# A change to a kernel

A Trainium2 kernel in raw Bass for eight cores. Each change is traced through the code before it is run; then its result is given, and at the end why.

## The inputs

From the reference program:

~~~python
kernel_name = 'mk_seq_postln_d2_jaxref_r8_812db2'
~~~

The reference program's inputs, by name, type and shape, before any split over the cores:

~~~text
L0_attn_x: float32 [4, 512, 512]
L0_attn_wq: float32 [512, 4096]
L0_attn_wk: float32 [512, 1024]
L0_attn_wv: float32 [512, 1024]
L0_attn_wo: float32 [4096, 512]
L0_ffn_w12: float32 [1024, 512]
L0_ffn_b12: float32 [1024]
L0_ffn_w3: float32 [512, 512]
L0_ffn_b3: float32 [512]
L1_attn_w_attn: float32 [512, 1536]
L1_attn_b_attn: float32 [1536]
L1_attn_w_proj: float32 [512, 512]
L1_attn_b_proj: float32 [512]
L1_ffn_w12: float32 [1024, 512]
L1_ffn_b12: float32 [1024]
L1_ffn_w3: float32 [512, 512]
L1_ffn_b3: float32 [512]
~~~

## The kernel

This version passes the check below. Parts that the changes do not touch are left out, as marked.

~~~python
import numpy as np
import concourse.bass as bass
from concourse import mybir
from contextlib import ExitStack
P = 128
CORES = 8
BATCH, SEQ, HID = 4, 512, 512
SHARE = CORES // BATCH
TT = SEQ // P
HC = HID // P
GROUPS, QH, HD = 8, 4, 128
L0_SCALE = float(HD) ** -0.5
# ... lines 13 to 24 left out
LOADS = [("kv0", "kv0", 1024), ("q0", "q0", 2048), ("kv1", "kv1", 1024), ("q1", "q1", 2048), ("o0", "o0", 2048)]
for _g in range(2, GROUPS):
    LOADS += [(f"kv{_g}", f"kv{_g % 2}", 1024), (f"q{_g}", f"q{_g % 2}", 2048),
              (f"o{_g - 1}", f"o{(_g - 1) % 2}", 2048)]
LOADS += [("up0a", "q0", 2048), ("o7", "o1", 2048), ("up0b", "q1", 2048), ("down0", "o0", 2048),
          ("key1", "kv", 2048), ("value1", "o1", 2048), ("query1", "q0", 2048), ("up1a", "q1", 2048),
          ("proj1", "o0", 2048), ("up1b", "o1", 2048), ("down1", "kv", 2048)]
SLOPES = ((2.0 ** (-2.0 ** (-(np.log2(H1) - 3)))) ** np.arange(1, H1 + 1, dtype=np.float32)).astype(np.float32)
LOAD_NO = {name: m for m, (name, _, _) in enumerate(LOADS)}
EARLY = 2
FIRST_FILL, LN_FILL, SCORES_FILL, SOFTMAX_FILL = 20, 24, 12, 12
QUERY_FILL = 10
Q0_STAGE = ((0, 512), (1, 512), (0, 0), (1, 0))
SLOT = {name: slot for name, slot, _ in LOADS}
def build(nc, x, xT, weights, b12, b12_rows, battn, bias_rows, rope, mask0, rel, ident, headscale, out):
    f32, f32r, i32 = mybir.dt.float32, mybir.dt.float32r, mybir.dt.int32
    ALU, ACT = mybir.AluOpType, mybir.ActivationFunctionType
    ctx = ExitStack()
    with ctx:
        def sb(name, shape, dt=f32):
            return ctx.enter_context(nc.sbuf_tensor(name, shape, dt))
        def sem(name):
            return ctx.enter_context(nc.semaphore(name))
        stage = sb("stage", [P, 2, 1024])
        w_h = {s: sb(f"w{s}_h", [P, HC * 512], f32r) for s in ("q0", "q1", "o0", "o1", "kv")}
        w_l = {s: sb(f"w{s}_l", [P, HC * 512], f32r) for s in ("q0", "q1", "o0", "o1", "kv")}
        xn = sb("xn", [P, TT, HID])
        xT_h = sb("xT_h", [P, HC, SEQ], f32r)
        xT_l = sb("xT_l", [P, HC, SEQ], f32r)
        k_hl = sb("k_hl", [P, 2, 2, SEQ], f32r)
        q_hl = sb("q_hl", [P, 2, 2, SEQ], f32r)
        v_hl = sb("v_hl", [P, 2, 2, TT, P], f32r)
        with nc.sbuf_tensor("pT_hl", [P, 2, 2, 7 * P], f32r) as pT_hl:
            pass
        v_pad = sb("v_pad", [P, TT, HID // PR * 3 * D1])
        v_pad_rest = sb("v_pad_rest", [P, 2 * 2 * 7 * P - TT * HID // PR * 3 * D1])
        ring = sb("ring", [P, 4, 512])
        aT_h = sb("aT_h", [P, 4, SEQ], f32r)
        aT_l = sb("aT_l", [P, 4, SEQ], f32r)
        probs_all = sb("probs", [P, 2048])
        work = sb("work", [P, 5, 512])
        tables = sb("tables", [P, 3 * SEQ])
        rel_t = sb("rel_t", [P, ROW])
        ident_t = sb("ident_t", [P, P])
        zeros_t = sb("zeros_t", [P, P])
        headscale_t = sb("headscale_t", [P, CH, 2])
        bias_t = sb("bias_t", [P, HID])
        b12_t = sb("b12_t", [P, 8])
        hb12_t = sb("hb12_t", [P, 8])
        battn_t = sb("battn_t", [P, 8])
        negmax = sb("negmax", [P, 8])
        negmax1 = sb("negmax1", [P, 12])
        sums = sb("sums", [P, 8])
        recips = sb("recips", [P, 8])
        sums1 = sb("sums1", [P, 2, H1])
        recips1 = sb("recips1", [P, 2, H1])
        stats = sb("stats", [P, 2, 6])
        meanvar = sb("meanvar", [P, 2, 2])
        newton = sb("newton", [P, 3, 2])
        k_h, k_l = k_hl[:, 0], k_hl[:, 1]
        q_h, q_l = q_hl[:, 0], q_hl[:, 1]
        pT_h, pT_l = pT_hl[:, 0], pT_hl[:, 1]
        x_raw = probs_all[:, :].rearrange("p (c s) -> p c s", c=HC)
        probs = probs_all[:, 0:1024].rearrange("p (a i k) -> p a i k", a=2, k=P)
        pT_raw = ring[:, :, :].rearrange("p a k -> p (a k)").rearrange("p (a j d k) -> p a j d k", a=2, d=2, k=P)
        cos_t, sin_t = tables[:, 0:SEQ], tables[:, SEQ:2 * SEQ]
        masks_t = tables[:, 2 * SEQ:2 * SEQ + 3 * P]
        older_t, same_T, older_T = (masks_t[:, a:a + P] for a in (0, P, 2 * P))
        bv_row, q_raw = tables[:, 0:HID], tuple(tables[:, a:a + OWN] for a in (HID, HID + OWN))
        recip_rows = tables[:, HID + 2 * OWN:HID + 3 * OWN].rearrange("p (i h d) -> p i h d", i=2, d=D1)
        work_all = work[:, :, :].rearrange("p a k -> p (a k)")
        probs_ring = [probs_all[:, 512 * a:512 * a + 512] for a in range(4)] + [ring[:, a, :] for a in (0, 1)]
        pT_ring = [work[:, a, :] for a in range(4)] + [ring[:, a, :] for a in (2, 3)]
        recipT, out1T = work[:, 4, 0:OWN], work[:, 4, OWN:2 * OWN]
        brows = stage[:, 0, :].rearrange("p (s f) -> p s f", s=2)
        gates = probs_all[:, :].rearrange("p (i s f) -> p i s f", i=2, s=2)
        tanhs = work_all[:, 0:2 * HID].rearrange("p (i s f) -> p i s f", i=2, s=2)
        k1_h, k1_l = (b[:, :, :, :].rearrange("p l b k -> p (l b) k") for b in (k_hl, q_hl))
        q1_h = v_hl[:, :, :, :, :].rearrange("p l b (e t) d -> p (l b) e (t d)", e=2)
        q1_l = (aT_h, aT_l)
        bank = [ctx.enter_context(nc.psum_tensor(f"bank{i}", [P, 512], f32)) for i in range(8)]
        A, S, T, O = bank[0:2], bank[2:4], bank[4:6], bank[6:8]
        S_pair = [b[:, :].rearrange("p (i d k) -> p i d k", i=2, d=2) for b in S]
        SC = bank[2], bank[3], bank[0], bank[1]
        s_ident = sem("identity_loaded")
        s_zeros = sem("zeros_ready")
        s_rope = sem("rotary_loaded")
        s_mask = sem("mask_loaded")
        s_const = sem("constants_loaded")
        s_rel = sem("distances_loaded")
        s_hb = sem("halved_bias_ready")
        s_x = sem("x_loaded")
        s_xraw = [sem(f"x_transposed_loaded{c}") for c in range(HC)]
        s_x0_h = sem("x_transposed_high_done")
        s_x0 = sem("x_transposed_ready")
        s_stage = [sem(f"stage_full{i}") for i in range(2)]
        s_high = sem("weights_high_done")
        s_high0 = sem("first_weights_high_done")
        s_q0raw = [sem(f"first_query_weights_loaded{h}") for h in range(QH)]
        s_q0 = sem("first_head_query_weights_split")
        s_split = [sem(f"weights_split{i}") for i in range(2)]
        s_bias = sem("bias_row_loaded")
        s_bv = sem("value_bias_row_loaded")
        s_biased = sem("residual_biased")
        s_store = sem("out_stored")
        s_ln = sem("layernorm_done")
        s_tr = sem("xT_bank_full")
        s_tr_h = sem("xT_high_done")
        s_xT = sem("xT_ready")
        s_a = [sem(f"proj_bank_full{i}") for i in range(2)]
        s_a_free = [sem(f"proj_bank_free{i}") for i in range(2)]
        s_s = [sem(f"score_bank_full{i}") for i in range(2)]
        s_kv0 = sem("first_key_or_value_bank_full")
        s_k_free = sem("first_key_bank_free")
        s_t = [sem(f"transpose_bank_full{i}") for i in range(2)]
        s_o = [sem(f"out_bank_full{i}") for i in range(2)]
        s_o_free = [sem(f"out_bank_free{i}") for i in range(2)]
        s_swap = [sem(f"swapped{i}") for i in range(2)]
        s_swap_free = [sem(f"swapped_free{i}") for i in range(2)]
        s_rot = sem("rotated")
        s_rot_h = sem("rotated_high_done")
        s_k = sem("k_ready")
        s_q = sem("q_ready")
        s_vT = sem("vT_copied")
        s_v_h = sem("v_high_done")
        s_v = sem("v_ready")
        s_merged = sem("score_triangles_merged")
        s_masked = sem("scores_masked")
        s_exp = sem("exp_done")
        s_recip = sem("reciprocals_ready")
        s_p = sem("probs_ready")
        s_pT_raw = sem("pT_masked")
        s_pT_h = sem("pT_high_done")
        s_pT = sem("pT_ready")
        s_aT_h = sem("aT_high_done")
        s_aT = sem("aT_ready")
        s_wo_last = sem("last_out_bank_full")
        s_whole = sem("last_out_added")
        s_up = sem("ffn_up_bank_full")
        s_tanh = sem("ffn_tanh_done")
        s_g = sem("gated_done")
        s_g_h = sem("gated_high_done")
        s_gT = sem("gated_ready")
        s_down = sem("ffn_down_bank_full")
        s_added = sem("ffn_down_added")
        s1_own = sem("own_tokens_gathered")
        s1_vproj = sem("l1_value_bank_full")
        s1_v = sem("l1_values_ready")
        s1_kproj = sem("l1_key_bank_full")
        s1_kh = sem("l1_k_high_done")
        s1_k = sem("l1_k_ready")
        s1_qproj = sem("l1_query_bank_full")
        s1_qraw = sem("l1_q_copied")
        s1_qh = sem("l1_q_high_done")
        s1_q = sem("l1_q_ready")
        s1_s = sem("l1_scores_full")
        s1_zero = sem("l1_value_gaps_zeroed")
        s1_masked = sem("l1_scores_masked")
        s1_exp = sem("l1_exp_done")
        s1_t = sem("l1_transposes_full")
        s1_pT = [sem(f"l1_pT_copied{i}") for i in range(2)]
        s1_pv = sem("l1_quad_pv_done")
        s1_recip = sem("l1_reciprocals_ready")
        s1_rows = sem("l1_reciprocal_rows_ready")
        s1_rowsT = sem("l1_reciprocal_bank_full")
        s1_recipT = sem("l1_reciprocals_transposed")
        s1_out = sem("l1_out_normalised")
        s1_aT_h = sem("l1_aT_high_done")
# ... lines 193 to 215 left out
        FFNS = ((1, 0, (0, 1)), (2, 256, (2, 3)))
        V_BANK = (0, 1, 6, 7)
        K_BANK, Q_BANK1 = (bank[2], bank[3], bank[0], bank[1]), (T[0], T[1], O[0], O[1])
        PROJ_BANK = (O[0], bank[0])
        XT_BANK, UP_BANK, GT_BANK, DOWN_BANK = ((bank[3], O[0]), T), bank[1:3], ((bank[3], bank[0]), T), O
        def after(eng, s, count):
            if count > 0:
                eng.wait_ge(s, count)
        def word(ap):
            return ap.bitcast(f32)
        def slot_of(name):
            slot = SLOT[name]
            return ("kv", 1024 if slot == "kv1" else 0) if slot.startswith("kv") else (slot, 0)
        def split_parts(name, i):
            key, off = slot_of(name)
            half = LOADS[LOAD_NO[name]][2] // 2
            return key, slice(off + i * half, off + (i + 1) * half), stage[:, i, 0:half]
        def stage_no(name, i):
            return LOAD_NO[name] - (LOAD_NO[name] > LOAD_NO["q0"])
        def q0_parts(h):
            i, at = Q0_STAGE[h]
            return slice(h * HC * P, (h + 1) * HC * P), stage[:, i, at:at + HC * P]
        def bank_uses(b, n):
            if n == 0:
                return 0
            return 3 * n - 1 if b else max(2, 3 * n - 2)
        def q_at(n, h):
            if n == 0:
                return ((1, 0), (0, 0), (1, 1), (0, 1))[h]
            return ((1, 0), (1, 1), (0, 2 - (n == 1)), (1, 2))[h]
        def q_done(n, h):
            b, use = q_at(n, h)
            return bank_uses(b, n) + use + 1
        def v_done(n):
            return bank_uses(0, n) + 1 + (n > 1)
        T_USE = (0, 2, 3, 4)
        def t_at(n, h):
            u = 5 * n + (1 if h is None else T_USE[h])
            return u % 2, u // 2
        def slope(H):
            return float(SLOPES[H])
        UNITS = 3 * H1 // 2
        QUADS, DUOS = UNITS // 4, UNITS // 2
        RING = 6
        def heads_of(u):
            quad, r = divmod(u, 4)
            c, kind = divmod(quad, 3)
            H = c * HPC + 2 * r
            if kind == 0:
                return [(H + e, 0, slice(e * XK, (e + 1) * XK)) for e in range(2)]
            return [(H + kind - 1, 1, slice(0, YK))]
        def outs_of(c):
            return (slice(0, OWN),) if c < CH - 1 else (slice(0, P), slice(P, OWN))
        def quad_of(c, i):
            return 3 * c + (2 if c < CH - 1 or i == 1 else 0)
        def out_no(c, i):
            return c + i
        block = ctx.enter_context(nc.Block())
        @block.sync
        def _(sp):
            def load_half(name, i):
                m = LOAD_NO[name]
                cols = LOADS[m][2] // 2
                after(sp, s_split[i], m)
                sp.dma_start(stage[:, i, 0:cols], weights[name][:, i * cols:(i + 1) * cols]).then_inc(s_stage[i], 16)
            def load(name):
                for i in range(2):
                    load_half(name, i)
            def load_bias(k, used):
                after(sp, s_biased, used)
                sp.dma_start(bias_t[:, :], bias_rows[k]).then_inc(s_bias, 16)
            def load_x(c):
                sp.dma_start(x_raw[:, c, :], xT[:, c, :]).then_inc(s_xraw[c], 16)
            def load_q0(h):
                _, raw = q0_parts(h)
                sp.dma_start(raw, weights["q0"][:, h * HC * P:(h + 1) * HC * P]).then_inc(s_q0raw[h], 16)
            load_half("kv0", 0)
            for c in range(HC):
                load_x(c)
            load_q0(0)
# ... lines 296 to 305 stand in the diff
            load("kv1")
            sp.dma_start(ident_t[:, :], ident).then_inc(s_ident, 16)
            load("q1")
            sp.dma_start(xn[:, :, :], x).then_inc(s_x, 16)
            for dst, src in ((headscale_t[:, :, :], headscale), (battn_t[:, :], battn), (b12_t[:, :], b12)):
                sp.dma_start(dst, src).then_inc(s_const, 16)
            sp.dma_start(rel_t[:, :], rel).then_inc(s_rel, 16)
            load_bias(0, 0)
            for name, _, _ in LOADS[4:LOAD_NO["value1"] + 1]:
                load(name)
            sp.wait_ge(s_masked, 8 * GROUPS)
            sp.dma_start(bv_row, bias_rows[3]).then_inc(s_bv, 16)
            load_bias(1, 4)
            load("query1")
            load("up1a")
            load("proj1")
            load_bias(2, 6)
            load("up1b")
            load("down1")
            sp.wait_ge(s_split[0], len(LOADS))
            sp.dma_start(stage[:, 0, :], b12_rows).then_inc(s_rows, 16)
            for i, t in enumerate(OWN_TILES):
                sp.wait_ge(s_ln, LN_DONE[-1] + i + 1)
                sp.dma_start(out[:, i, :], xn[:, t, :]).then_inc(s_store, 16)
            sp.wait_ge(s_store, 2 * 16)
        @block.gpsimd
        def _(pool):
            highs = [0]
            def split_part(key, part, src):
                pool.sem_inc(s_seen["pool"], 1)
                for a in range(part.start, part.stop, 256):
                    piece, raw = slice(a, a + 256), src[:, a - part.start:a - part.start + 256]
                    highs[0] += 1
                    nc.gpsimd.tensor_copy(w_h[key][:, piece], raw).then_inc(s_high, 1)
                    pool.wait_ge(s_high, highs[0])
                    last = nc.gpsimd.tensor_tensor(w_l[key][:, piece], raw, word(w_h[key][:, piece]), ALU.subtract)
                return last
            def split_half(name, i):
                pool.wait_ge(s_stage[i], 16 * stage_no(name, i) + 16)
                split_part(*split_parts(name, i)).then_inc(s_split[i], 1)
            def split(name):
                for i in range(2):
                    split_half(name, i)
            def add_bias(k, transposed, tiles):
                pool.wait_ge(s_bias, 16 * k + 16)
                pool.wait_ge(s_tr, transposed)
                for t in tiles:
                    nc.gpsimd.tensor_tensor(xn[:, t, :], xn[:, t, :], bias_t[:, :], ALU.add).then_inc(s_biased, 1)
            def add_own_bias(i):
                pool.wait_ge(s_bias, 32)
# ... lines 356 to 366 stand in the diff
                    if name[0] == "k":
                        if g == 0:
                            pool.wait_ge(s_kv0, 2)
                        else:
                            pool.wait_ge(s_a[0], v_done(g))
                    elif name[0] == "q":
                        pool.wait_ge(s_a[q_at(g, 3)[0]], q_done(g, 3))
                    else:
                        pool.wait_ge(s_o[1], 4 * g + 4)
                elif name in ("up0a", "up0b"):
                    pool.wait_ge(s_a[1], q_done(LAST - (name == "up0a"), 3))
                elif name == "down0":
                    pool.wait_ge(s_o[1], 4 * (LAST - 1) + 4)
                elif name == "key1":
                    pool.wait_ge(s_a[0], v_done(LAST))
                elif name == "value1":
                    add_bias(0, 2, (0, 1))
                    pool.wait_ge(s_wo_last, TT)
                    gaps = v_pad[:, :, :].rearrange("p t (h s) -> p (t h) s", s=3 * D1)[:, :, D1:2 * D1]
                    nc.gpsimd.memset(gaps, 0.0).then_inc(s1_zero, 1)
                split(name)
            add_bias(0, 4, (2, 3))
            pool.wait_ge(s_up, 4 + 2)
            split("query1")
            add_own_bias(0)
            pool.wait_ge(s_up, 8)
            split("up1a")
            add_own_bias(1)
            pool.wait_ge(s_down, 4)
            split("proj1")
            pool.wait_ge(s1_vproj, TT)
            split("up1b")
            pool.wait_ge(s1_kproj, CH)
            split("down1")
            for c in range(CH - 1):
                pool.wait_ge(s1_recip, c + 1)
                after(pool, s1_rowsT, c)
                nc.gpsimd.tensor_copy(recip_rows, recips1[:, :, c * HPC:(c + 1) * HPC].unsqueeze(3)
                                      .to_broadcast([P, 2, HPC, D1])).then_inc(s1_rows, 1)
                pool.wait_ge(s1_out, c + 1)
                nc.gpsimd.tensor_copy(aT_h[:, c, 0:OWN], out1T).then_inc(s1_aT_h, 1)
                pool.wait_ge(s1_aT_h, c + 1)
                nc.gpsimd.tensor_tensor(aT_l[:, c, 0:OWN], out1T, word(aT_h[:, c, 0:OWN]), ALU.subtract).then_inc(s1_aT, 1)
            pool.wait_ge(s_bias, 48)
            for i, t in enumerate(OWN_TILES):
                pool.wait_ge(s2_tr, 2 * i + 2)
                nc.gpsimd.tensor_tensor(xn[:, t, :], xn[:, t, :], bias_t[:, :], ALU.add).then_inc(s_biased, 1)
        def three(out_ap, ah, al, bh, bl, first=True, last=True, skip=False):
            nc.tensor.matmul(out_ap, ah, bh, start=first, stop=False, skip_group_check=skip)
            nc.tensor.matmul(out_ap, ah, bl, start=False, stop=False, skip_group_check=skip)
            return nc.tensor.matmul(out_ap, al, bh, start=False, stop=last, skip_group_check=skip)
        def project(out_ap, name, width, col, moving, each=None, chunks=range(HC)):
            key, off = slot_of(name)
            for c in chunks:
                if each:
                    each(c)
                a = off + c * width + col
                last = three(out_ap, w_h[key][:, a:a + P], w_l[key][:, a:a + P],
                             moving(xT_h, c), moving(xT_l, c), c == 0, c == HC - 1)
            return last
        def all_tokens(part, c):
            return part[:, c, :]
        def own_tokens(part, c):
            return part[:, c, :].rearrange("p (y a s) -> p y a s", y=2, a=4)[:, :, 0:4:2, :]
        def down(out_ap, name, lo, chunks=range(4)):
            key, _ = slot_of(name)
            for c in chunks:
                last = three(out_ap, aT_h[:, c, lo:lo + P], aT_l[:, c, lo:lo + P],
                             w_h[key][:, c * 512:(c + 1) * 512], w_l[key][:, c * 512:(c + 1) * 512],
                             c == 0, c == 3)
            return last
        def k_bank(n):
            return O[1] if n < 2 else A[0]
        def v_bank(n):
            return O[0] if n == 0 else A[0]
        @block.tensor
        def _(pe):
            def weight_half_ready(name, i):
                pe.wait_ge(s_split[i], LOAD_NO[name] + 1)
            def weights_ready(name):
                for i in range(2):
                    pe.wait_ge(s_split[i], LOAD_NO[name] + 1)
            def transpose_x(ev):
                ln, tiles, _ = TRANSPOSES[ev]
                after(pe, s_xT, 2 * ev)
                if ev == 0:
                    pe.wait_ge(s_pT_raw, QH * GROUPS)
                    fill(T[0][:, 0:P], LN_FILL)
                for i, t in enumerate(tiles):
                    pe.wait_ge(s_ln, LN_DONE[ln] + i + 1)
                    for c in range(HC):
                        at = (c % 2) * 256 + i * P
                        last = nc.tensor.transpose(T[c // 2][:, at:at + P], xn[:, t, c * P:(c + 1) * P], ident_t[:, :])
                        if i == 1 and c % 2:
                            last.then_inc(s_tr, 1)
            def fill_zeros(count):
                for _ in range(count):
                    nc.tensor.matmul(T[0][:, 0:P], zeros_t[:, :], zeros_t[:, :], start=True, stop=True)
            def fill(out, count):
                for _ in range(count):
                    nc.tensor.transpose(out, ident_t[:, :], ident_t[:, :])
            def xT_chunk(ev):
                def each(c):
                    if c % 2 == 0:
                        pe.wait_ge(s_xT, 2 * ev + c // 2 + 1)
                return each
            def project_early(out_ap, name, width, moving, ev):
                w, _ = slot_of(name)
                for c in range(HC):
                    if c % 2 == 0:
                        pe.wait_ge(s_tr_h, 2 * ev + c // 2 + 1)
                    a = slice(c * width, c * width + P)
                    nc.tensor.matmul(out_ap, w_h[w][:, a], moving(xT_h, c), start=c == 0, stop=False)
                    nc.tensor.matmul(out_ap, w_l[w][:, a], moving(xT_h, c), start=False, stop=False)
                for c in range(HC):
                    xT_chunk(ev)(c)
                    nc.tensor.matmul(out_ap, w_h[w][:, c * width:c * width + P], moving(xT_l, c), start=False,
                                     stop=c == HC - 1)
            def l0_step(n):
                front, back = n < GROUPS, n > 0
                n1, p, pb = n - 1, n % 2, (n - 1) % 2
                def x_chunk(c):
                    pe.wait_ge(s_x0, c + 1)
                def k(n):
                    weight_half_ready(f"kv{n}", 0)
                    if n == 1:
                        pe.wait_ge(s_k_free, 1)
                    elif n > 1:
                        pe.wait_ge(s_a_free[0], bank_uses(0, n))
                    project(k_bank(n)[:, :], f"kv{n}", P, 0, all_tokens, x_chunk if n == 0 else None) \
                        .then_inc(s_kv0 if n < 2 else s_a[0], 1)
                def v(n):
                    weight_half_ready(f"kv{n}", 1)
                    if n > 0:
                        pe.wait_ge(s_a_free[0], v_done(n) - 1)
                    project(v_bank(n)[:, :], f"kv{n}", P, HC * P, all_tokens).then_inc(s_a[0] if n else s_kv0, 1)
                def q(n, h):
# ... lines 504 to 509 stand in the diff
                    after(pe, s_a_free[b], q_done(n, h) - 1)
                    project(A[b][:, :], f"q{n}", P, h * HC * P, all_tokens).then_inc(s_a[b], 1)
                def scores(h):
                    pe.wait_ge(s_q, 4 * n + h + 1)
                    if h == 0:
                        pe.wait_ge(s_k, n + 1)
                    for i in range(TT):
                        if i % 2 == 0:
                            after(pe, s_exp, 4 * (4 * n + h - 1) + i + 2)
                        lo = P if i == 0 else 0
                        k0 = (i - 1) * P + lo
                        last = three(S[i // 2][:, (i % 2) * 256 + lo:(i % 2) * 256 + 256],
                                     q_h[:, h % 2, i * P:(i + 1) * P], q_l[:, h % 2, i * P:(i + 1) * P],
                                     k_h[:, p, k0:(i + 1) * P], k_l[:, p, k0:(i + 1) * P])
                        if i % 2 == 1:
                            last.then_inc(s_s[i // 2], 1)
                def t_bank_free(n, h):
                    if h is None:
                        after(pe, s_pT_raw, 4 * n)
                    elif h == 2:
                        pe.wait_ge(s_v, n + 1)
                    else:
                        after(pe, s_pT_raw, 4 * n + (-1, 1, None, 2)[h])
                def transposes(n, h):
                    if n == 0 and h == 0:
                        pe.wait_ge(s_ident, 16)
                    t_bank_free(n, h)
                    b = t_at(n, h)[0]
                    if n == 0 and h == 3:
                        fill(T[b][:, 0:P], SOFTMAX_FILL)
                    pe.wait_ge(s_p, 4 * n + h + 1)
                    for i in range(TT):
                        last = nc.tensor.transpose(T[b][:, i * P:(i + 1) * P], probs[:, h % 2, i, :], ident_t[:, :])
                    last.then_inc(s_t[b], 1)
                def v_transposes():
                    pe.wait_ge(s_vT, n + 1)
                    t_bank_free(n, None)
                    b = t_at(n, None)[0]
                    for t in range(TT):
                        last = nc.tensor.transpose(T[b][:, t * P:(t + 1) * P], work[:, 4, t * P:(t + 1) * P],
                                                   ident_t[:, :])
                    last.then_inc(s_t[b], 1)
                def pv(n, h):
                    b, p = h % 2, n % 2
                    pe.wait_ge(s_pT, 4 * n + h + 1)
                    if h == 0:
                        pe.wait_ge(s_v, n + 1)
                    if n == 0 and h == 1:
                        pe.wait_ge(s_k_free, 2)
                    after(pe, s_o_free[b], 4 * n + h // 2)
                    for j in range(TT):
                        w = 2 * P if j < 3 else P
                        seg = slice(j * 2 * P, j * 2 * P + w)
                        last = three(O[b][:, j * P:j * P + w], v_hl[:, p, 0, j, :], v_hl[:, p, 1, j, :],
                                     pT_h[:, h % 2, seg], pT_l[:, h % 2, seg], j == 0, j == 3, skip=True)
                    last.then_inc(s_o[b], 1)
                def wo_tile(t):
                    b = t % 2
                    if t == 0:
                        weights_ready(f"o{n1}")
                        pe.wait_ge(s_aT, 4 * n1 + 3)
                    after(pe, s_o_free[b], 4 * n1 + 2 + t // 2)
                    if t == 0:
                        down(O[b][:, :], f"o{n1}", 0, range(3))
                        pe.wait_ge(s_aT, 4 * n1 + 4)
                        down(O[b][:, :], f"o{n1}", 0, (3,)).then_inc(s_o[b], 1)
                    else:
                        down(O[b][:, :], f"o{n1}", t * P).then_inc(s_o[b], 1)
                def wo_last(t, chunks):
                    for c in chunks:
                        if t == 0:
                            pe.wait_ge(s_aT, 4 * n1 + c + 1)
                        last = down(bank[t][:, :], f"o{n1}", t * P, (c,))
                    if chunks[-1] == HC - 1:
                        last.then_inc(s_wo_last, 1)
                def wo_chunk(c):
                    if c == 0:
                        weights_ready(f"o{n1}")
                        for b in range(2):
                            pe.wait_ge(s_a_free[b], bank_uses(b, GROUPS))
# ... lines 590 to 890 left out
        def _(act):
# ... lines 892 to 1088 left out
            def first_queries_high(h):
                part, raw = q0_parts(h)
                act.wait_ge(s_q0raw[h], 16)
                copy(w_h["q0"][:, part], raw).then_inc(s_high0, 1)
# ... lines 1093 to 1165 left out
        def _(dve):
# ... lines 1167 to 1484 left out
            def first_weights_low(name, i):
                key, part, src = split_parts(name, i)
                dve.wait_ge(s_high0, 1)
                low(w_l[key][:, part], src, w_h[key][:, part]).then_inc(s_split[i], 1)
            def first_queries_low(h):
                part, raw = q0_parts(h)
                dve.wait_ge(s_high0, h + 2)
                low(w_l["q0"][:, part], raw, w_h["q0"][:, part]).then_inc(s_split[0] if h else s_q0, 1)
# ... lines 1493 to 1668 left out
~~~

## The check

Each version is built for the chip and then run in the instruction-level simulator with its race detector on. The run must end, and the outputs must be finite and agree with the reference within bounds. A version can fail by a data race, a semaphore race, a deadlock, NaN or inf, wrong values, a read of memory that it has not written, or a refusal by the build. The simulator fills memory that was never written with NaN and refuses most reads of bytes that still belong to an earlier tile.

## Change 1, to the kernel above

~~~diff
--- before.py
+++ after.py
@@ -296,10 +296,10 @@
             for dst, src in ((cos_t, rope[0]), (sin_t, rope[1])):
                 sp.dma_start(dst, src).then_inc(s_rope, 16)
             load_q0(1)
+            sp.wait_ge(s_split[0], 1)
+            load_q0(2)
             load_half("kv0", 1)
             sp.dma_start(masks_t, mask0).then_inc(s_mask, 16)
-            sp.wait_ge(s_split[0], 1)
-            load_q0(2)
             sp.wait_ge(s_split[1], 1)
             load_q0(3)
             sp.wait_ge(s_split[1], 2)
@@ -356,11 +356,11 @@
                 pool.wait_ge(s1_own, i + 1)
                 t = OWN_TILES[i]
                 nc.gpsimd.tensor_tensor(xn[:, t, :], xn[:, t, :], bias_t[:, :], ALU.add).then_inc(s_biased, 1)
+            pool.wait_ge(s_q0raw[2], 16)
+            split_part("q0", *q0_parts(2)).then_inc(s_q0, 1)
             split_half("kv0", 1)
-            for h in (2, 3):
-                pool.wait_ge(s_q0raw[h], 16)
-                last = split_part("q0", *q0_parts(h))
-            last.then_inc(s_split[1], 1)
+            pool.wait_ge(s_q0raw[3], 16)
+            split_part("q0", *q0_parts(3)).then_inc(s_split[1], 1)
             for name, _, _ in LOADS[EARLY:LOAD_NO["query1"]]:
                 if name[0] in "kqo" and name[-1] in "234567" and len(name) <= 3:
                     g = int(name[-1]) - 2
@@ -504,6 +504,8 @@
                     if n == h == 0:
                         fill_zeros(QUERY_FILL)
                         pe.wait_ge(s_q0, 1)
+                    elif n == 0 and h == 2:
+                        pe.wait_ge(s_q0, 2)
                     else:
                         weight_half_ready(f"q{n}", h // 2)
                     b = q_at(n, h)[0]
~~~

### Trace

1. The hunks, in order.
   - SP: `sp.wait_ge(s_split[0], 1)` and `load_q0(2)` move ahead of `load_half("kv0", 1)` and the mask DMA. This touches `stage[:, 0, 0:512]`, `stage[:, 1, 0:512]`, `s_q0raw[2]`, `s_stage[1]` and `s_mask`.
   - Pool: the split of q0 head 2 moves ahead of `split_half("kv0", 1)` and now increments `s_q0`. Head 3 alone increments `s_split[1]`.
   - PE: `q(0, 2)` waits for `s_q0 >= 2` instead of `s_split[1] >= 2`.

2. Can SP and Pool block each other? SP waits for `s_split[0] >= 1`, which comes from `first_weights_low` on DVE for kv0 half 0. That needs `s_high0 >= 1` and the first load, which SP issued earlier. SP then issues q0 head 2 and kv0 half 1. Pool waits for `s_q0raw[2] >= 16`, splits, then waits for `s_stage[1] >= 16` (`stage_no("kv0", 1)` = 0), splits and raises `s_split[1]` to 1. SP's `sp.wait_ge(s_split[1], 1)` passes, head 3 loads, and Pool raises `s_split[1]` to 2. `sp.wait_ge(s_split[1], 2)` follows. No cycle appears in these printed lines.

3. Are the staging bytes safe? `Q0_STAGE` gives head 0 `(0, 512)`, head 1 `(1, 512)`, head 2 `(0, 0)` and head 3 `(1, 0)`. Head 2 overwrites the kv0 half 0 bytes, columns 0:512 of stage 0, whose DVE reader has incremented `s_split[0]` to 1. Head 3 overwrites kv0 half 1 in stage 1, whose Pool reader incremented `s_split[1]` to 1. Then kv1 half 0 overwrites head 2's bytes. Its gate still includes `s_split[1] >= 2`, incremented by Pool's last head 3 instruction, behind head 2 in Pool's queue. The Trainium skill's GPSIMD Engine Reference says each core goes through its own share in instruction order, and completion needs all eight cores. Head 3's completion therefore covers head 2's reads. This closes.

4. Does the Pool reorder disturb `s_high`? `highs[0]` grows by one per 256-column piece: head 2 uses 1 and 2, kv0 half 1 uses 3 and 4, head 3 uses 5 and 6. Each wait matches the copy before it. `s_seen["pool"]` is still incremented three times; its definition is left out.

5. The counts seen by PE's later waits: `v(0)` needs `s_split[1] >= 1`, which is kv0 half 1, since Pool's head 2 does not increment that semaphore. Head 1 needs `s_split[0] >= 2`, from DVE's kv0 half 0 and head 1. Head 3 needs `s_split[1] >= 2`. Head 2 needs `s_q0 >= 2`: one increment from DVE head 0 and one from Pool head 2, so both must have happened. That wait names a full total and is sound.

6. The lower wait on the same semaphore is `pe.wait_ge(s_q0, 1)` for `n == h == 0`. Before the change, only `first_queries_low(0)` on DVE incremented `s_q0` in the printed lines, through `s_split[0] if h else s_q0`. Now Pool also does, after `pool.wait_ge(s_q0raw[2], 16)`. Can Pool's increment be the one that brings it to 1?

7. The ordering behind Pool's increment runs: DVE finishes kv0 half 0, `s_split[0]` becomes 1, SP issues head 2, its DMA lands, and Pool splits it. DVE's head 0 increment instead needs `dve.wait_ge(s_high0, 2)`, hence ACT's high copy of head 0 after `s_q0raw[0] >= 16`. SP issues head 0 before head 2, but does that order their landing? The Trainium skill's DMA: Bandwidth & Descriptors says that in general completion is not FIFO per issuing engine, and even an ordered landing would not order ACT's and DVE's work on head 0 before Pool's increment. Nothing printed makes Pool wait for `s_q0 >= 1`, `s_high0 >= 2` or `s_split[0] >= 2` before incrementing.

8. Could DVE program order close it? Only if `first_queries_low(0)` stood before the kv0 half 0 low pass. The call sites are left out. The `s_high0` thresholds are 1 for kv0, 2 for head 0 and 3 for head 1, which points to kv0 first. Under that order, DVE's head 0 low pass is unordered with Pool's head 2 increment.

9. The consequence: with Pool first, `s_q0` is 1 while `w_l["q0"]` for head 0 may be unwritten, and `project(A[b]...)` reads it. The wait for 1 can be met by either of two unordered increments from different engines. Actual timing probably favours DVE, so the data may be right, yet the semaphore ambiguity remains. By contrast, `s_split[0]` changes from DVE to Pool at kv1 only behind SP's `after(sp, s_split[i], m)` with m = 2, so that handover is ordered.

10. Forecast: the staging reuse and progress checks close on the printed waits. The earliest fault is the shared `s_q0`, whose threshold 1 no longer identifies head 0. A semaphore race should be reported, with a possible data race on the head 0 weights behind it. The remaining doubt is the left-out DVE call order.

Verdict before the run: it fails with a semaphore race (chance of passing: 7 in 100).

### Result

The version failed with a semaphore race.

~~~text
SemaphoreRace: Pool (I-225) increments semaphore 122:first_head_query_weights_split from 1 to 2 and is not ordered after PE (I-1173)'s wait for it >= 1, which can be met by DVE (I-6126) (incremented it to 1) and also by this update: on hardware the wait may pass after either.
~~~

## Trying a fix

Steps 6 to 9 found this fault: Pool (I-225) is the head 2 increment, DVE (I-6126) the head 0 one, and PE (I-1173) the wait for semaphore 122 at 1. Head 2 needs its own semaphore, which adds no wait to Pool.

~~~diff
--- before.py
+++ after.py
@@ -123,4 +123,5 @@
         s_q0raw = [sem(f"first_query_weights_loaded{h}") for h in range(QH)]
         s_q0 = sem("first_head_query_weights_split")
+        s_q0_third = sem("third_head_query_weights_split")
         s_split = [sem(f"weights_split{i}") for i in range(2)]
         s_bias = sem("bias_row_loaded")
@@ -358,5 +359,5 @@
                 nc.gpsimd.tensor_tensor(xn[:, t, :], xn[:, t, :], bias_t[:, :], ALU.add).then_inc(s_biased, 1)
             pool.wait_ge(s_q0raw[2], 16)
-            split_part("q0", *q0_parts(2)).then_inc(s_q0, 1)
+            split_part("q0", *q0_parts(2)).then_inc(s_q0_third, 1)
             split_half("kv0", 1)
             pool.wait_ge(s_q0raw[3], 16)
@@ -506,5 +507,5 @@
                         pe.wait_ge(s_q0, 1)
                     elif n == 0 and h == 2:
-                        pe.wait_ge(s_q0, 2)
+                        pe.wait_ge(s_q0_third, 1)
                     else:
                         weight_half_ready(f"q{n}", h // 2)
~~~

Each semaphore now has one printed producer and a wait for its full count of 1, so neither wait can be met by the wrong head. The patch needs one more hardware semaphore; the printed names leave room, though some lines are left out. A fault hidden behind the first is the remaining doubt and weighs little. Chance of passing: 85 in 100.

The patched version passed the check.

The patched version passed in the simulator; it was not run on a chip. The run confirms that a separate semaphore for head 2 removes the reported race and that no second fault showed. The patch cures the fault: PE still starts head 2 on its own count, and Pool gains no wait. It gives up one more hardware semaphore. The three edits were tested only together.

## Why change 1 failed

For a wait for at least a count, an increment that the wait did not count is safe when it is ordered after the wait, or after the increments that it counted. The message states the first half; Pool's increment had neither order.

Before the change the printed lines gave `s_q0` one producer, DVE, and head 2 was covered by the `s_split[1]` count that Pool raised in its own order. A chip could be harmed if Pool came first, since `w_l["q0"]` of head 0 might not yet be written; that order was not run.

The trace in hindsight. The forecast was right. Steps 6 and 7 decided it. Step 5 calls the wait for `s_q0 >= 2` sound, and for that threshold it is, since 1 + 1 = 2 needs both increments; step 6 then turns to the lower wait. Step 8 rests on left-out DVE calls; the message shows that their order does not close the race. Step 9 adds a guess at timing. The result does not show wrong data, and the possible data race was not run. The patched version's pass bears out, in the simulator only, the progress, staging and `s_split` counts of steps 2 to 5.

To carry over. When a change adds an increment to an existing semaphore, above all from a second engine, check every lower wait on that semaphore, not just the new total: where such a wait could also be met by the new increment, that increment has to be ordered after the wait or after the increments that it counts, be counted in that wait's total, or have its own semaphore.
